# A change to a kernel

A Trainium2 kernel in raw Bass. Each change is traced through the code before it is run; then its result is given, and at the end why.

## The inputs

The reference program's inputs, by name, type and shape:

~~~text
x: float32 [32, 128, 128]
ctx_1024: float32 [32, 128, 128]
L0_attn_w_in: float32 [384, 128]
L0_attn_b_in: float32 [384]
L0_attn_w_out: float32 [128, 128]
L0_attn_b_out: float32 [128]
L0_xattn_wq: float32 [1024, 128]
L0_xattn_wk: float32 [1024, 128]
L0_xattn_wv: float32 [1024, 128]
L0_xattn_wo: float32 [128, 1024]
L0_ffn_up: float32 [8, 256, 128]
L0_ffn_gate: float32 [8, 256, 128]
L0_ffn_down: float32 [8, 128, 256]
L0_ffn_router: float32 [8, 128]
L0_ffn_w_up_s: float32 [256, 128]
L0_ffn_w_gate_s: float32 [256, 128]
L0_ffn_w_down_s: float32 [128, 256]
~~~

## The kernel

This version passes the check below. Parts that the changes do not touch are left out, as marked.

~~~python
from contextlib import ExitStack
import concourse.bass as bass
from concourse import mybir
F32 = mybir.dt.float32
BF16 = mybir.dt.bfloat16
U32 = mybir.dt.uint32
ALU = mybir.AluOpType
ACT = mybir.ActivationFunctionType
AX = mybir.AxisListType
NB = 32
NH = 16
NE = 8
S_SELF = float(8.0 ** -0.5)
S_X = 0.125
CHUNKS = [19, 13]
DEPTH = 4
SINP = [0, 0, 0, 0]
LEAD = {"A": 1.3, "B1": -2.5, "B2": -1, "C": -1.2, "D": 0, "E": 0.15, "F": 0, "tile": 2.4, "rate": 0.5}
TILES = [n + 7 for n in CHUNKS]
NT = sum(TILES)
def on(*args, **kw):
    return args, kw
def op_activation(e, *x, **k):
    return e.activation(*x, **k)
def op_bn_aggr(e, *x, **k):
    return e.bn_aggr(*x, **k)
def op_bn_stats(e, *x, **k):
    return e.bn_stats(*x, **k)
def op_matmul(e, *x, **k):
    return e.matmul(*x, **k)
def op_max(e, *x, **k):
    return e.max(*x, **k)
def op_max_index(e, *x, **k):
    return e.max_index(*x, **k)
def op_memset(e, *x, **k):
    return e.memset(*x, **k)
def op_reciprocal(e, *x, **k):
    return e.reciprocal(*x, **k)
def op_scalar_tensor_tensor(e, *x, **k):
    return e.scalar_tensor_tensor(*x, **k)
def op_tensor_copy(e, *x, **k):
    return e.tensor_copy(*x, **k)
def op_tensor_reduce(e, *x, **k):
    return e.tensor_reduce(*x, **k)
def op_tensor_scalar(e, *x, **k):
    return e.tensor_scalar(*x, **k)
def op_tensor_tensor(e, *x, **k):
    return e.tensor_tensor(*x, **k)
def op_transpose(e, *x, **k):
    return e.transpose(*x, **k)
def op_load_expert(e, at, index_g, index_d):
    at.append(e.value_load(index_g, min_val=0, max_val=7 * 512))
    at.append(e.value_load(index_d, min_val=0, max_val=7 * 256))
def op_matmul_expert(e, out, lhsT, table, at):
    return e.matmul(out, lhsT, table[:, bass.ds(at[0], 512)], start=True, stop=True)
def op_matmul_expert2(e, out, lhs, table, at):
    e.matmul(out, lhs[:, 0, :], table[:, bass.ds(at[1], 128)], start=True, stop=False)
    return e.matmul(out, lhs[:, 1, :], table[:, bass.ds(at[1] + 128, 128)], start=False, stop=True)
def op_dma_start(e, *x):
    return e.dma_start(*x)
def op_scatter(e, out, index, in_):
    return e.indirect_dma_start(out=out, out_offset=bass.IndirectOffsetOnAxis(ap=index, axis=0), in_=in_,
                                in_offset=None)
def op_gather(e, out, in_, index):
    return e.indirect_dma_start(out=out, out_offset=None, in_=in_,
                                in_offset=bass.IndirectOffsetOnAxis(ap=index, axis=0))
def size(ap):
    n = 1
    for k in ap.shape[1:]:
        n *= k
    return n
def pe_ns(fn, x, k):
# ... lines 73 to 80 left out
    if fn is op_transpose:
        return n * (0.84 if w.dtype == F32 else 0.42)
    ns = n / 2.4 * (4 if w.dtype == F32 else 1)
    return ns * {32: 0.35, 64: 0.63}.get(out.shape[0], 1)
def dve_ns(fn, x, k):
    n = max(size(a) for a in (*x[0:2], k.get("out"), k.get("in0")) if hasattr(a, "shape"))
    return (105 if fn is op_reciprocal else 65) + 1.05 * n
def act_ns(fn, x, k):
    return 53 + 0.83 * size(x[0]) + (93 if "accum_out" in k else 0) + (93 if "bias" in k else 0)
def pool_ns(fn, x, k):
    return 210 + (1.98 if size(x[0]) < 512 or x[-1] is ALU.add else 1.55) * size(x[0])
DMA_NS = 2400
def when(toks):
    t = 0
    for k in toks:
        if isinstance(k, Ring):
            s = k.next()
            t = max(t, when(s.free) if s else 1e9)
        elif isinstance(k, (list, set)) or (isinstance(k, tuple) and (not k or isinstance(k[0], tuple))):
            t = max(t, when(k))
        elif k:
            t = max(t, k[2])
    return t
class Queue:
    def __init__(self, sem, cost, lag):
        self.sem, self.n, self.ops, self.seen, self.cost, self.lag, self.clock = sem, 0, [], {}, cost, lag, 0
    def wait(self, *toks):
        for t in toks:
            if t is None:
                continue
            if isinstance(t, list):
                self.wait(*t)
                continue
            sem, val, _ = t
            if self.seen.get(id(sem), 0) < val:
                self.seen[id(sem)] = val
                self.ops.append(lambda e, sem=sem, val=val: e.wait_ge(sem, val))
    def do(self, fn, what, *toks, sig=True):
        self.wait(*toks)
        self.clock = max(self.clock, when(toks)) + self.cost(fn, *what)
        if not sig:
            self.ops.append(lambda e: fn(e, *what[0], **what[1]))
            return None
        self.n += 1
        self.ops.append(lambda e: fn(e, *what[0], **what[1]).then_inc(self.sem, 1))
        return (self.sem, self.n, self.clock + self.lag)
    def dma(self, stream, out, in_, *toks):
        return self.dma_by(op_dma_start, stream, on(out, in_), *toks)
    def dma_by(self, fn, stream, what, *toks):
        self.wait(*toks)
        stream[1] += 16
        self.clock = max(self.clock, when(toks)) + (450 if fn is op_dma_start else 1000)
        self.ops.append(lambda e: fn(e, *what[0]).then_inc(stream[0], 16))
        return (stream[0], stream[1], self.clock + DMA_NS)
class Slot:
    def __init__(self, ap, i):
        self.ap, self.i, self.free, self.held = ap, i, [], False
    def release(self, *toks):
        self.free = list(toks)
        self.held = False
class Ring:
    def __init__(self, aps):
        self.slots, self.at = [Slot(a, i) for i, a in enumerate(aps)], 0
    def next(self):
        n = len(self.slots)
        for i in range(n):
            s = self.slots[(self.at + i) % n]
            if not s.held:
                return s
        return None
    def take(self):
        s = self.next()
        assert s, f"all buffers are held: {self.slots[0].ap}"
        self.at = (s.i + 1) % len(self.slots)
        s.held = True
        return s, s.free
class Banks(Ring):
    def next(self):
        return min((s for s in self.slots if not s.held), key=lambda s: when(s.free), default=None)
def build(nc, A):
    ctx = ExitStack()
    with ctx:
        def sb(name, shape, dt=F32):
            return ctx.enter_context(nc.sbuf_tensor(name, shape, dt))
        def sem(name):
            return ctx.enter_context(nc.semaphore(name))
        def stream(name):
            return [sem(name), 0]
        pe, dve, act, pool, sp = (Queue(sem(f"q_{n}"), cost, lag) for n, cost, lag in (
            ("pe", pe_ns, 200), ("dve", dve_ns, 140), ("act", act_ns, 180), ("pool", pool_ns, 90), ("sp", None, 0)))
        P = ctx.enter_context(nc.psum_tensor("P", [128, 8, 512], F32))
        bank = [P[:, k, :] for k in range(8)]
        ps = Banks(bank)
        ident = sb("ident", [128, 128])
        identb = sb("identb", [128, 128], BF16)
        cos = sb("cos", [128, 128])
        sin = sb("sin", [128, 128])
        mask = sb("mask", [128, 128], BF16)
        iota = sb("iota", [128, 8])
# ... lines 180 to 184 left out
        OH = sb("OH", [128, NB, NE], BF16)
# ... lines 186 to 193 left out
        woutT = sb("woutT", [128, 128])
        wqT = sb("wqT", [128, 8, 128])
        wkT = sb("wkT", [128, 8, 128])
        wvT = sb("wvT", [128, 8, 128])
        woT = sb("woT", [128, 8, 128])
# ... lines 199 to 203 left out
        def staged(parts):
            s, free = stage.take()
            st = stage_stream[(stage.at - 1) % 4]
            for dst, src in parts:
                t = sp.dma(st, dst(s.ap), src, *free)
            return s, t
        stage_stream = [stream(f"d_st{i}") for i in range(4)]
        d_c = stream("d_c")
        for dst, src in ((ident, A["ident"]), (cos, A["cos"]), (sin, A["sin"]), (iota, A["iota"]),
                         (bqk, A["bqk"]), (bv, A["bvb"]),
                         (bo, A["bob"]), (steps, A["steps"]), (tri[:, :, :].rearrange("p a b -> p (a b)"), A["tri"])):
            t_c = sp.dma(d_c, dst[:, :], src)
        t_z = pool.do(op_memset, on(zero[:, :], 0.0))
        t_on = pool.do(op_memset, on(ones[:, :], 1.0))
        d_zero = stream("d_zero")
        t_idb = dve.do(op_tensor_copy, on(identb[:, :], ident[:, :]), t_c)
        t_nh = pool.do(op_memset, on(nhalf[:, :], -0.5))
        maskf, free = stage.take()
        st = stage_stream[(stage.at - 1) % 4]
        t = sp.dma(st, maskf.ap[:, 0, :], A["mask"])
        t_mask = dve.do(op_tensor_copy, on(mask[:, :], maskf.ap[:, 0, :]), t)
        maskf.release(t_mask)
        upf, free = stage.take()
        st = stage_stream[(stage.at - 1) % 4]
        t = sp.dma(st, upf.ap[:, 0, :], A["upper"])
        t_up = dve.do(op_tensor_copy, on(upper[:, :], upf.ap[:, 0, :]), t)
        upf.release(t_up)
        flip = [0]
        def evac(out, in_, *toks):
            flip[0] ^= 1
            if flip[0]:
                return dve.do(op_tensor_copy, on(out, in_), *toks)
            return act.do(op_activation, on(out, in_, ACT.Copy), *toks)
        def turn(s, t, n, outs, rows=128):
            done = []
            for b0 in range(0, n, 4):
                k = min(4, n - b0)
                p, pf = ps.take()
                for j in range(k):
                    tt = pe.do(op_transpose, on(p.ap[:, j * 128:j * 128 + rows],
                                                          s.ap[0:rows, b0 + j, :], ident[0:rows, 0:rows]),
                               t, t_c, *pf, sig=(j == k - 1))
                    pf = []
                ts = []
                for n_, (o, i) in enumerate(outs(b0, k, p.ap)):
                    if n_:
                        flip[0] ^= 1
                    ts.append(evac(o, i, tt))
                p.release(*ts)
                done += ts
                last = tt
            s.release(last)
            return done
        def v3(ap, k):
            return ap[:, 0:k * 128].rearrange("p (a n) -> p a n", a=k)
        W = {}
        def setup_a():
            s, t = staged([(lambda a: a[:, 0:3, :], A["L0_attn_w_in"].rearrange("(a p) d -> p a d", p=128)),
                           (lambda a: a[:, 3, :], A["L0_attn_w_out"])])
            W["a"] = turn(s, t, 4, lambda b0, k, p: [
                (winT[:, 0:256].rearrange("p (j d h) -> p j h d", j=2, d=8),
                 p[:, 0:256].rearrange("p (j h d) -> p j h d", j=2, d=8)),
                (winT[:, 256:384], p[:, 256:384]), (woutT[:, :], p[:, 384:512])])
            yield [ps]
            for name, dst in (("L0_xattn_wk", wkT), ("L0_xattn_wq", wqT)):
                src = A[name].rearrange("(t h f e) d -> h e f t d", t=8, h=2, e=2)
                s, t = staged([(lambda a, q=2 * h + e: a[32 * q:32 * q + 32, :, :], src[h, e])
                               for h in range(2) for e in range(2)])
                W[name] = turn(s, t, 8, lambda b0, k, p, dst=dst: [(dst[:, b0:b0 + 4, :], v3(p, 4))])
                yield [ps]
            s, t = staged([(lambda a: a[:, :, :], A["L0_xattn_wv"].rearrange("(t p) d -> p t d", p=128))])
            W["wv"] = turn(s, t, 8, lambda b0, k, p: [(wvT[:, b0:b0 + 4, :], v3(p, 4))])
            yield [ps]
            s, t = staged([(lambda a: a[:, :, :], A["L0_xattn_wo"].rearrange("o (t p) -> o t p", p=128))])
            W["wo"] = turn(s, t, 8, lambda b0, k, p: [(woT[:, b0:b0 + 4, :], v3(p, 4))])
            yield [ps]
        def setup_f():
# ... lines 281 to 283 left out
            W["f"] = []
            for half in range(2):
                for q, name in ((0, "L0_ffn_gate"), (1, "L0_ffn_up")):
                    src = A[name][4 * half:4 * half + 4].rearrange("e (t p) c -> p (e t) c", p=128)
                    s, t = staged([(lambda a: a[:, :, :], src)])
                    W["f"] += turn(s, t, 8, lambda b0, k, p, q=q, half=half: [
                        (wgu[:, 4 * half + b0 // 2:4 * half + b0 // 2 + 2, 256 * q:256 * q + 256],
                         p[:, :].rearrange("p (e n) -> p e n", e=2))])
                    yield [ps]
                src = A["L0_ffn_down"][4 * half:4 * half + 4].rearrange("e c (t h) -> c e t h", t=2)
                s, t = staged([(lambda a: a[:, :, :].rearrange("p (e t) h -> p e t h", t=2), src)])
                W["f"] += turn(s, t, 8, lambda b0, k, p, half=half: [
                    (wd[:, 4 * half + b0 // 2:4 * half + b0 // 2 + 2, :, :].rearrange("p e t n -> p (e t) n"), v3(p, 4))])
                yield [ps]
            s, t = staged([(lambda a: a[:, 0:2, :], A["L0_ffn_w_gate_s"].rearrange("(t p) c -> p t c", p=128)),
                           (lambda a: a[:, 2:4, :], A["L0_ffn_w_up_s"].rearrange("(t p) c -> p t c", p=128)),
                           (lambda a: a[:, 4:6, :], A["L0_ffn_w_down_s"].rearrange("c (t h) -> c t h", t=2))])
            def outs(b0, k, p):
                if b0 == 0:
                    return [(wgu[:, NE, :], p[:, :])]
                return [(wd[:, NE, :, :], v3(p, 2))]
            W["f"] += turn(s, t, 6, outs)
            yield ()
        xs = Ring([sb(f"x{i}", [128, 128]) for i in range(3)])
        d_x = [stream(f"d_x{i}") for i in range(3)]
        cs = Ring([sb(f"cx{i}", [128, 128]) for i in range(2)])
        d_cx = [stream(f"d_cx{i}") for i in range(2)]
        xab = Ring([sb(f"xab{i}", [128, 128]) for i in range(5)])
# ... lines 312 to 321 left out
        QS = Ring([sb(f"QS{i}", [75, NH, 128], BF16) for i in range(3)])
        KS = [sb(f"KS{i}", [75, NH, 128], BF16) for i in range(3)]
# ... lines 324 to 326 left out
        PS = Ring([sb(f"PS{i}", [128, 4, 128]) for i in range(4)])
# ... lines 328 to 335 left out
        t12 = Ring([sb(f"t12_{i}", [128, 4, 128]) for i in range(4)])
        rot = Ring([sb(f"rot{i}", [128, 2, 8, 128]) for i in range(2)])
        V = Ring([sb(f"V{i}", [128, NH, 64]) for i in range(2)])
        mxs = Ring([sb(f"mxs{i}", [128, 16]) for i in range(2)])
        mx = Ring([sb(f"mx{i}", [128, 16]) for i in range(8)])
        PX = Ring([sb(f"PX{i}", [128, 4, 128]) for i in range(3)])
        PT = Ring([sb(f"PT{i}", [128, 4, 128]) for i in range(3)])
# ... lines 343 to 375 left out
        def load(b, key, ring, st, name):
            s, free = ring.take()
            i = s.i
            loads[key, b] = (s, sp.dma(st[i], s.ap[:, :], A[name][b], *free))
        def norm(x_ap, out, *toks):
            s, free = st6.take()
            a = dve.do(op_bn_stats, on(s.ap[:, 0:6], x_ap), *toks, *free)
            a = dve.do(op_bn_aggr, on(s.ap[:, 6:8], s.ap[:, 0:6]), a)
            a = dve.do(op_tensor_scalar, on(s.ap[:, 8:9], s.ap[:, 7:8], 1e-5, None, ALU.add), a)
            a = pool.do(op_tensor_tensor, on(s.ap[:, 9:10], s.ap[:, 8:9], nhalf[:, :], ALU.pow), a, t_nh)
            yield a
            o, free = out
            a = dve.do(op_tensor_scalar, on(o, x_ap, s.ap[:, 6:7], s.ap[:, 9:10], ALU.subtract, ALU.mult),
                       a, *free)
            s.release(a)
            return a
        def transp(src, dst, toks, ring):
            p, pf = ring.take()
            a = pe.do(op_transpose, on(p.ap[:, 0:128], src, ident[:, :]), *toks, *pf)
            d, df = dst
            c = evac(d, p.ap[:, 0:128], a, *df)
            p.release(c)
            return a, c
        ST = {}
        passed = set()
        def stage_a(b):
# ... lines 402 to 447 left out
            K = KS[i]
            Z = A["z_qk"]
            ts = sp.dma(d_zs[b % 2], Z[b].rearrange("j m p t -> p j m t"), pt.ap[:, :, :, :], a)
            for g in range(3):
                for m in range(3):
                    sp.dma(d_sk[i], Q.ap[24 * g + 8 * m:24 * g + 8 * m + 8, :, :],
                           Z[b, 0, g].rearrange("(d h) t -> d h t", d=8), ts, *Qf)
                td = sp.dma(d_sk[i], K[24 * g:24 * g + 24, :, :],
                            Z[b, 1].rearrange("m (d h) t -> (m d) h t", d=8), ts, t_ks, *Qf)
            pt.release(ts)
            ST["A", b] = (xa, t2, vp, tv, Q, K, td)
        def stage_b1(b):
            xa, t2, vp, tv, Q, K, td = ST["A", b]
            yield [td, ps]
            m, mf = mxs.take()
            for g in range(4):
                p, pf = ps.take()
                for c in range(4):
                    h = 4 * g + c
                    t = pe.do(op_matmul, on(p.ap[:, c * 128:c * 128 + 128], Q.ap[0:72, h, :],
                                                           K[0:72, h, :], start=True, stop=True),
                              td, *pf, sig=(c == 3))
                    pf = []
                yield t
# ... lines 472 to 477 left out
            f = nmf[b % 2]
            a = dve.do(op_tensor_scalar, on(f[:, 0, :], m.ap[:, :], -1.0, None, ALU.mult), t, *nf)
            m.release(a)
            a = dve.do(op_tensor_copy, on(n.ap[:, 0, :], f[:, 0, :]), a)
            a = dve.do(op_tensor_tensor, on(f[:, 1, :], f[:, 0, :], n.ap[:, 0, :], ALU.subtract), a)
            a = dve.do(op_tensor_copy, on(n.ap[:, 1, :], f[:, 1, :]), a)
            a = dve.do(op_tensor_tensor, on(n.ap[:, 2, :], f[:, 1, :], n.ap[:, 1, :], ALU.subtract), a)
            yield [a, ps]
            p, pf = ps.take()
            pb = p.ap[0:48, 0:64].bitcast(BF16)
            a = pe.do(op_transpose, on(pb, n.ap[:, :, :].rearrange("p a h -> p (a h)"), identb[:, :]),
                      a, t_idb, *pf)
            c = act.do(op_activation, on(nmT[b % 2][:, :], pb, ACT.Copy), a, ST.get(("nmT", b % 2)))
            p.release(c)
            n.release(a)
            t = sp.dma(d_zn[b % 2], A["z_nm"][b], nmT[b % 2][:, :], c)
            tn = sp.dma(d_nm[b % 2], Q.ap[72:75, :, :], A["z_nm"][b].rearrange("(j h) t -> j h t", j=3), t)
            ST["nmT", b % 2] = t
            ST["B1", b] = tn
        def stage_b2(b):
            xa, t2, vp, tv, Q, K, td = ST["A", b]
            tn = ST["B1", b]
            yield [tn, ps]
            prev = []
            for g in range(4):
                p, pf = ps.take()
                for c in range(4):
                    h = 4 * g + c
                    t = pe.do(op_matmul, on(p.ap[:, c * 128:c * 128 + 128], K[0:75, h, :], Q.ap[0:75, h, :],
                                            start=True, stop=True), tn, *pf, sig=(c == 3))
                if g == 3:
                    Q.release(t)
                yield t
                s, sf = PS.take()
                te = act.do(op_activation, on(s.ap[:, :, :].rearrange("p h q -> p (h q)"), p.ap, ACT.Exp,
                                              scale=S_SELF), t, *sf)
                p.release(te)
                prev.append((s, te))
                yield [te, ps] if g == 3 else [ps]
            o, of = ps.take()
            for g in range(4):
                s, te = prev[g]
                for c in range(4):
                    h = 4 * g + c
                    tp = pe.do(op_matmul, on(o.ap[32 * c:32 * c + 32, g * 128:(g + 1) * 128], vp.ap[:, h, :],
                                             s.ap[:, c, :], start=True, stop=True), te, tv, *of, sig=(c == 3))
                s.release(tp)
            vp.release(tp)
            ot, otf = oT.take()
            c = act.do(op_activation, on(ot.ap[:, :], o.ap, ACT.Copy), tp, *otf)
            o.release(c)
            passed.add(("b2", b))
            yield [c, ps]
            p, pf = ps.take()
            for g in range(4):
                t = pe.do(op_transpose, on(p.ap[:, g * 128:g * 128 + 128], ot.ap[:, g * 128:g * 128 + 128],
                                                     ident[:, :]), c, *pf, sig=(g == 3))
                pf = []
            ot.release(t)
            pv = p.ap.rearrange("p (h d) -> p h d", h=NH)
            r, rf = rs.take()
            a = dve.do(op_reciprocal, on(r.ap[:, :].rearrange("p (h a) -> p h a", a=1), pv[:, :, 8:9]), t, *rf)
            n, nf = cn.take()
            a = dve.do(op_tensor_tensor, on(n.ap[:, :].rearrange("p (h d) -> p h d", h=NH), pv[:, :, 0:8],
                                                 r.ap[:, :].rearrange("p (h a) -> p h a", a=1).to_broadcast([128, NH, 8]),
                                                 ALU.mult), a, *nf)
            p.release(a)
            r.release(a)
            yield [a, ps]
            nt, ntf = cnT.take()
            tp, c = transp(n.ap[:, :], (nt.ap[:, :], ntf), [a], ps)
            n.release(tp)
            yield [c, ps]
            p, pf = ps.take()
            t = pe.do(op_matmul, on(p.ap[:, 0:128], nt.ap[:, :], woutT[:, :], start=True, stop=True), c, *pf)
            nt.release(t)
            x, xf = x1.take()
            a = dve.do(op_tensor_tensor, on(x.ap[:, :], p.ap[:, 0:128], xa.ap[:, :], ALU.add), t, t2, *xf)
            p.release(a)
            xa.release(a)
            yield a
            l, lf = lnr.take()
            tl = yield from norm(x.ap[:, :], (l.ap[:, :], lf), a)
            yield [tl, ps]
            ct, cf = cT.take()
            tp, c = transp(l.ap[:, :], (ct.ap[:, :], cf), [tl], ps)
            l.release(tp)
            ST["B", b] = (x, a, ct, c)
        def stage_c(b):
            if b + 1 < NB:
                load(b + 1, "c", cs, d_cx, "ctx_1024")
            cx, tcx = loads["c", b]
            yield [tcx, ps]
            xt, xf = cxT.take()
            tp, tk = transp(cx.ap[:, :], (xt.ap[:, :], xf), [tcx, t_c], ps)
            cx.release(tp)
            yield [tk, ps]
            R, Rf = rot.take()
            x, a, ct, tq = ST["B", b]
            tr = []
            for j, src, ts, w, name in ((1, xt, tk, wkT, "L0_xattn_wk"), (0, ct, tq, wqT, "L0_xattn_wq")):
                for half in range(2):
                    p, pf = ps.take()
                    for c in range(4):
                        t = pe.do(op_matmul, on(p.ap[:, c * 128:c * 128 + 128], w[:, 4 * half + c, :],
                                                src.ap[:, :], start=True, stop=True),
                                  ts, W[name], *pf, sig=(c == 3))
                        pf = []
                    if j == 0 and half == 1:
                        ct.release(t)
                    yield [t, t12]
                    T, Tf = t12.take()
                    r = R.ap[:, j, 4 * half:4 * half + 4, :]
                    a1 = dve.do(op_tensor_tensor, on(
                        r, p.ap.rearrange("p (c t) -> p c t", c=4),
                        cos[:, :].rearrange("p (a t) -> p a t", a=1).to_broadcast([128, 4, 128]), ALU.mult), t, *Rf)
                    yield a1
                    for q in range(4):
                        u = q ^ 1
                        t = act.do(op_activation, on(T.ap[32 * q:32 * q + 32, :, :].rearrange("p c t -> p (c t)"),
                                                     p.ap[32 * u:32 * u + 32, :], ACT.Copy), t, a1, *Tf, sig=(q == 3))
                    p.release(t)
                    yield t
                    t = (pool if SINP[2 * j + half] else dve).do(op_tensor_tensor, on(
                        T.ap[:, :, :], T.ap[:, :, :],
                        sin[:, :].rearrange("p (a t) -> p a t", a=1).to_broadcast([128, 4, 128]), ALU.mult), t)
                    yield t
                    t = pool.do(op_tensor_tensor, on(r, r, T.ap[:, :, :], ALU.add), t)
                    T.release(t)
                    tr.append(t)
                    yield [ps]
            v, vf = V.take()
            tv = []
            for half in range(2):
                p, pf = ps.take()
                t = pe.do(op_matmul, on(p.ap, xt.ap[:, :],
                                             wvT[:, 4 * half:4 * half + 4, :].rearrange("p a n -> p (a n)"),
                                             start=True, stop=True), W["wv"], *pf)
                yield t
                c = act.do(op_activation, on(v.ap[:, 8 * half:8 * half + 8, :].rearrange("p h d -> p (h d)"),
                                                  p.ap, ACT.Copy), t, *vf)
                p.release(c)
                tv.append(c)
                yield [ps]
            xt.release(t)
            ST["C", b] = (R, tr, v, tv)
        def stage_d(b):
            R, tr, v, tv = ST["C", b]
            x, tx1, _, _ = ST["B", b]
            yield [tr, ps]
            m, mf = mx.take()
            nb, nbf = mx.take()
            sm, smf = mx.take()
            ri, rif = mx.take()
            hist = {}
            outs = []
            for g in range(7):
                if g < 4:
                    p, pf = ps.take()
                    pe.do(op_matmul, on(p.ap.rearrange("p (c k) -> p c k", c=4), identb[:, :],
                                        mask[:, :].rearrange("p (a k) -> p a k", a=1).to_broadcast([128, 4, 128]),
                                        start=True, stop=False,
                                        skip_group_check=True), t_idb, t_mask, *pf, sig=False)
                    for c in range(4):
                        q = 4 * (g // 2) + c
                        lo = 64 * (g % 2)
                        t = pe.do(op_matmul, on(p.ap[:, c * 128:c * 128 + 128], R.ap[lo:lo + 64, 0, q, :],
                                                R.ap[lo:lo + 64, 1, q, :], start=False, stop=(c == 3),
                                                skip_group_check=True), tr, sig=(c == 3))
                    if g == 3:
                        R.release(t)
                yield [t, ps, oX] if g in (4, 6) else t
                if g < 4:
                    t = dve.do(op_tensor_reduce, on(m.ap[:, 4 * g:4 * g + 4],
                                                    p.ap.rearrange("p (h k) -> p h k", h=4), AX.X, ALU.max), t, *mf)
                    t = dve.do(op_tensor_scalar, on(nb.ap[:, 4 * g:4 * g + 4], m.ap[:, 4 * g:4 * g + 4], -S_X, None,
                                                    ALU.mult), t, *nbf)
                if 3 <= g and (g - 3) % 2:
                    k = g - 3
                    o, of = ps.take()
                    for c in range(4):
                        for u in range(2):
                            pt, to = hist[k - 1 + u]
                            h = 4 * (k - 1) + 2 * c + u
                            tp = pe.do(op_matmul, on(o.ap[64 * u:64 * u + 64, c * 128:c * 128 + 128], v.ap[:, h, :],
                                                     pt.ap[:, c, :], start=True, stop=True), to, tv, *of,
                                       sig=(c == 3 and u == 1))
                    hist[k][0].release(tp)
                    hist[k - 1][0].release(tp)
                    ox, oxf = oX.take()
                    to = evac(ox.ap[:, :, :].rearrange("p h q -> p (h q)"), o.ap, tp, *oxf)
                    o.release(to)
                    outs.append((ox, to))
                yield [t, hist[g - 2][1], ps, PT] if 2 <= g < 6 else t
                if g < 4:
                    e_, ef = PX.take()
                    for c in range(4):
                        h = 4 * g + c
                        te = act.do(op_activation, on(e_.ap[:, c, :], p.ap[:, c * 128:c * 128 + 128], ACT.Exp,
                                                      bias=nb.ap[:, h:h + 1], scale=S_X, accum_out=sm.ap[:, h:h + 1]),
                                    t, *ef, *smf)
                    p.release(te)
                    hist[g] = [e_, te]
                if 1 <= g < 5:
                    k = g - 1
                    e_, t1 = hist[k]
                    t1 = dve.do(op_reciprocal, on(ri.ap[:, 4 * k:4 * k + 4], sm.ap[:, 4 * k:4 * k + 4]), t1, *rif)
                    t1 = pool.do(op_tensor_tensor, on(
                        e_.ap[:, :, :], e_.ap[:, :, :],
                        ri.ap[:, 4 * k:4 * k + 4].rearrange("p (h a) -> p h a", a=1).to_broadcast([128, 4, 128]),
                        ALU.mult), t1)
                    hist[k] = [e_, t1]
                if 2 <= g < 6:
                    n, tn = hist[g - 2]
                    pp, pf = ps.take()
                    for c in range(4):
                        tn = pe.do(op_transpose, on(pp.ap[:, c * 128:c * 128 + 128], n.ap[:, c, :], ident[:, :]),
                                   tn, *pf, sig=(c == 3))
                    n.release(tn)
                    pt, ptf = PT.take()
                    tt = evac(pt.ap[:, :, :].rearrange("p h q -> p (h q)"), pp.ap, tn, *ptf)
                    pp.release(tt)
                    hist[g - 2] = [pt, tt]
                if g == 4:
                    passed.add(("d", b))
# ... lines 703 to 722 left out
        def stage_e(b):
# ... lines 724 to 734 left out
            ST["E", b] = (y, a, et, c)
        def gated(p, T, Tf, H, Hf, t):
            t = act.do(op_activation, on(T.ap[:, 0, :], p.ap[:, 0:256], ACT.Tanh, scale=0.5), t, *Tf)
            t = dve.do(op_scalar_tensor_tensor, on(out=T.ap[:, 1, :], in0=T.ap[:, 0, :], scalar=1.0,
                                                   in1=p.ap[:, 0:256], op0=ALU.add, op1=ALU.mult), t)
            t = dve.do(op_scalar_tensor_tensor, on(out=H.ap[:, :, :].rearrange("p a n -> p (a n)"), in0=T.ap[:, 1, :],
                                                   scalar=0.5, in1=p.ap[:, 256:512], op0=ALU.mult, op1=ALU.mult),
                       t, *Hf)
            p.release(t)
            T.release(t)
            return t
        def stage_f(b):
# ... lines 747 to 751 left out
            U = lgu[b % 2]
# ... lines 753 to 780 left out
        def dispatch(k):
# ... lines 782 to 829 left out
            for b in range(b0, b0 + n + 2):
# ... lines 831 to 833 left out
                if b >= b0 + 2:
                    c, r, tr = rows.pop(0)
                    yield [tr, d]
                    t = pool.dma_by(op_scatter, d_sc[r.i], on(A["z_xs"][k], pos[:, c:c + 1], r.ap[:, :]), tr, d, t_zero)
                    r.release(t)
                    ts.append(t)
                    yield [ers]
            ST["xs", k] = ts[-3:]
            ST["pos", k] = d
        def tile(k, j):
            r0 = 128 * (j - sum(TILES[:k]))
            yield [xst]
# ... lines 846 to 849 left out
            at = []
            pe.do(op_load_expert, on(at, exg[0:1, j:j + 1], exd[0:1, j:j + 1]), ST["ex", k], sig=False)
            xt, xtf = xsT.take()
            tp, t = transp(x.ap[:, :], (xt.ap[:, :], xtf), [t], ps)
            x.release(tp)
            yield [t, ps, hb, th]
            p, pf = ps.take()
            t = pe.do(op_matmul_expert, on(p.ap, xt.ap[:, :], wguf, at), t, *pf)
            xt.release(t)
            T, Tf = th.take()
            H, Hf = hb.take()
            t = gated(p, T, Tf, H, Hf, t)
            yield [t, ps, hT]
            p, pf = ps.take()
            for c in range(2):
                t = pe.do(op_transpose, on(p.ap[:, c * 128:c * 128 + 128], H.ap[:, c, :], ident[:, :]), t, *pf,
                          sig=(c == 1))
            H.release(t)
            G, Gf = hT.take()
            t = evac(G.ap[:, :, :].rearrange("p a n -> p (a n)"), p.ap[:, 0:256], t, *Gf)
            p.release(t)
            yield [t, ps, yst]
# ... lines 872 to 875 left out
            i = y.i
            t = evac(y.ap[:, :], p.ap[:, 0:128], t, *yf)
            p.release(t)
            t = sp.dma(d_yst[i], A["z_ys"][k][r0:r0 + 128, :], y.ap[:, :], t)
            y.release(t)
            ST.setdefault(("ys", k), []).append(t)
        def collect(k):
            b0, n = sum(CHUNKS[:k]), CHUNKS[k]
            got = []
            for b in range(b0, b0 + n + 2):
                if b < b0 + n:
                    yield [yg, ST["ys", k][-3:]]
                    y, yf = yg.take()
                    got.append((b, y, pool.dma_by(op_gather, d_yg[y.i], on(y.ap[:, :], A["z_ys"][k], pos[:, b:b + 1]),
                                                  ST["pos", k], ST["ys", k][-3:], *yf)))
                if b >= b0 + 2:
                    c, y, t = got.pop(0)
                    yield t
                    o, of = xo.take()
                    a = dve.do(op_tensor_tensor, on(o.ap[:, :], y.ap[:, :], xsum[:, c, :], ALU.add), t, ST["F", c],
                               *of)
                    y.release(a)
                    o.release(sp.dma(d_o[o.i], A["out"][c], o.ap[:, :], a))
        def run(g):
            for _ in g:
                pass
        load(0, "x", xs, d_x, "x")
        run(setup_a())
        load(0, "c", cs, d_cx, "ctx_1024")
        for k, n in enumerate(TILES):
            t_zero = sp.dma(d_zero, A["z_xs"][k].rearrange("(j p) d -> p j d", p=128),
                            zero[:, :].rearrange("p (a d) -> p a d", a=1).to_broadcast([128, n, 128]), t_z)
        jobs = {("setup", 0): (0, setup_f, (), [])}
        for b in range(NB):
            jobs["A", b] = (b + LEAD["A"], stage_a, (b,), [("a", b - 1), ("b2", b - 3)])
            jobs["B1", b] = (b + LEAD["B1"], stage_b1, (b,), [("A", b), ("B1", b - 1)])
            jobs["B2", b] = (b + LEAD["B2"], stage_b2, (b,), [("B1", b), ("b2", b - 1), ("C", b - 3), ("D", b - 4)])
            jobs["C", b] = (b + LEAD["C"], stage_c, (b,), [("B2", b), ("C", b - 1), ("D", b - 2)])
            jobs["D", b] = (b + LEAD["D"], stage_d, (b,), [("C", b), ("d", b - 1), ("setup", 0)])
            jobs["E", b] = (b + LEAD["E"], stage_e, (b,), [("D", b), ("E", b - 1), ("F", b - 2)])
            jobs["F", b] = (b + LEAD["F"], stage_f, (b,), [("E", b), ("F", b - 1)])
        for k, n in enumerate(CHUNKS):
            b0, t0, T = sum(CHUNKS[:k]), sum(TILES[:k]), TILES[k]
            jobs["dispatch", k] = (b0 + n, dispatch, (k,), [("F", b0 + n - 1), ("collect", k - 1)])
            for j in range(T):
                jobs["tile", t0 + j] = (b0 + n + LEAD["tile"] + LEAD["rate"] * j, tile, (k, t0 + j),
                                        [("dispatch", k), ("tile", t0 + j - DEPTH)])
            jobs["collect", k] = (b0 + n + 12, collect, (k,), [("tile", t0 + T - 1 - u) for u in range(DEPTH)])
        todo, live = list(jobs), []
        while todo or live:
            for j in list(todo):
                prio, f, args, before = jobs[j]
                if all(q[1] < 0 or q in passed for q in before):
                    live.append([(), prio, j, f(*args)])
                    todo.remove(j)
            live.sort(key=lambda v: (max(when([v[0]]) - pe.clock, 0), v[1], v[2]))
            v = live[0]
            assert when([v[0]]) < 1e9, [u[2] for u in live]
            try:
                v[0] = next(v[3])
            except StopIteration:
                live.pop(0)
                passed.add(v[2])
        for st in d_o:
            sp.wait((st[0], st[1], 0))
        block = ctx.enter_context(nc.Block())
        for name, q in (("sync", sp), ("tensor", pe), ("vector", dve), ("scalar", act), ("gpsimd", pool)):
            def body(eng, q=q):
                for op in q.ops:
                    op(eng)
            {"sync": block.sync, "tensor": block.tensor, "vector": block.vector, "scalar": block.scalar,
             "gpsimd": block.gpsimd}[name](body)
_INS = ['x', 'ctx_1024', 'L0_attn_w_in', 'L0_attn_b_in', 'L0_attn_w_out', 'L0_attn_b_out', 'L0_xattn_wq',
        'L0_xattn_wk', 'L0_xattn_wv', 'L0_xattn_wo', 'L0_ffn_up', 'L0_ffn_gate', 'L0_ffn_down', 'L0_ffn_router',
        'L0_ffn_w_up_s', 'L0_ffn_w_gate_s', 'L0_ffn_w_down_s']
def kernel(**inputs):
# ... lines 952 to 955 left out
    freqs = (f(1.0) / f(10000.0) ** (np.arange(0, 64, 2, dtype=f) / f(64))).astype(f)
    ang = np.arange(128, dtype=f)[:, None] * freqs[None, :]
    c, s = np.cos(ang).astype(f).T, np.sin(ang).astype(f).T
    i, j = np.arange(128)[:, None], np.arange(128)[None, :]
    band = np.where((j <= i) & (j >= i - 32), f(0), f(-1e30)).astype(f)
    arrays = {n: np.ascontiguousarray(inputs[n]) for n in _INS}
    arrays["ident"] = np.eye(128, dtype=f)
    arrays["cos"] = np.concatenate([c] * 4)
    arrays["sin"] = np.concatenate([-s, s, -s, s])
    arrays["mask"] = band
    arrays["iota"] = np.tile(np.arange(8, dtype=f), (128, 1))
    arrays["steps"] = np.tile(np.arange(32, dtype=f) * f(128), (128, 1))
    arrays["tri"] = np.tile(np.tril(np.ones((8, 8), f), -1).reshape(1, 64), (128, 1))
# ... lines 969 to 974 left out
    A = {n: nc.dram_tensor(f"in_{n}", a.shape, mybir.dt.from_np(a.dtype), kind="ExternalInput").ap()
         for n, a in arrays.items()}
    A["out"] = nc.dram_tensor("out_0", (32, 128, 128), F32, kind="ExternalOutput").ap()
    A["z_qk"] = nc.dram_tensor("z_qk", (32, 2, 3, 128, 128), BF16, kind="Internal").ap()
    A["z_nm"] = nc.dram_tensor("z_nm", (32, 48, 128), BF16, kind="Internal").ap()
    A["z_e"] = nc.dram_tensor("z_e", (32, 128, 128), F32, kind="Internal").ap()
    A["z_xs"] = [nc.dram_tensor(f"z_xs{i}", (n * 128, 128), F32, kind="Internal").ap() for i, n in enumerate(TILES)]
    A["z_ys"] = [nc.dram_tensor(f"z_ys{i}", (n * 128, 128), F32, kind="Internal").ap() for i, n in enumerate(TILES)]
# ... lines 983 to 986 left out
~~~

## The check

Each version is built for the chip and then run in the instruction-level simulator with its race detector on. The run must end, and the outputs must be finite and agree with the reference within bounds. A version can fail by a data race, a semaphore race, a deadlock, NaN or inf, wrong values, a read of memory that it has not written, or a refusal by the build. The simulator fills memory that was never written with NaN and refuses most reads of bytes that still belong to an earlier tile.

## Change 1, to the kernel above

~~~diff
--- before.py
+++ after.py
@@ -15,7 +15,7 @@
 CHUNKS = [19, 13]
 DEPTH = 4
 SINP = [0, 0, 0, 0]
-LEAD = {"A": 1.3, "B1": -2.5, "B2": -1, "C": -1.2, "D": 0, "E": 0.15, "F": 0, "tile": 2.4, "rate": 0.5}
+LEAD = {"A": 1.3, "B1": -2.5, "B2": -1, "C": -1.2, "R": [-1.2, -1.2, -1.2, -1.2], "D": 0, "E": 0.15, "F": 0, "tile": 2.4, "rate": 0.5}
 TILES = [n + 7 for n in CHUNKS]
 NT = sum(TILES)
 def on(*args, **kw):
@@ -572,40 +572,7 @@
             tp, tk = transp(cx.ap[:, :], (xt.ap[:, :], xf), [tcx, t_c], ps)
             cx.release(tp)
             yield [tk, ps]
-            R, Rf = rot.take()
-            x, a, ct, tq = ST["B", b]
-            tr = []
-            for j, src, ts, w, name in ((1, xt, tk, wkT, "L0_xattn_wk"), (0, ct, tq, wqT, "L0_xattn_wq")):
-                for half in range(2):
-                    p, pf = ps.take()
-                    for c in range(4):
-                        t = pe.do(op_matmul, on(p.ap[:, c * 128:c * 128 + 128], w[:, 4 * half + c, :],
-                                                src.ap[:, :], start=True, stop=True),
-                                  ts, W[name], *pf, sig=(c == 3))
-                        pf = []
-                    if j == 0 and half == 1:
-                        ct.release(t)
-                    yield [t, t12]
-                    T, Tf = t12.take()
-                    r = R.ap[:, j, 4 * half:4 * half + 4, :]
-                    a1 = dve.do(op_tensor_tensor, on(
-                        r, p.ap.rearrange("p (c t) -> p c t", c=4),
-                        cos[:, :].rearrange("p (a t) -> p a t", a=1).to_broadcast([128, 4, 128]), ALU.mult), t, *Rf)
-                    yield a1
-                    for q in range(4):
-                        u = q ^ 1
-                        t = act.do(op_activation, on(T.ap[32 * q:32 * q + 32, :, :].rearrange("p c t -> p (c t)"),
-                                                     p.ap[32 * u:32 * u + 32, :], ACT.Copy), t, a1, *Tf, sig=(q == 3))
-                    p.release(t)
-                    yield t
-                    t = (pool if SINP[2 * j + half] else dve).do(op_tensor_tensor, on(
-                        T.ap[:, :, :], T.ap[:, :, :],
-                        sin[:, :].rearrange("p (a t) -> p a t", a=1).to_broadcast([128, 4, 128]), ALU.mult), t)
-                    yield t
-                    t = pool.do(op_tensor_tensor, on(r, r, T.ap[:, :, :], ALU.add), t)
-                    T.release(t)
-                    tr.append(t)
-                    yield [ps]
+            ST["cx", b] = (xt, tk)
             v, vf = V.take()
             tv = []
             for half in range(2):
@@ -619,10 +586,50 @@
                 p.release(c)
                 tv.append(c)
                 yield [ps]
-            xt.release(t)
-            ST["C", b] = (R, tr, v, tv)
+            ST["C", b] = (v, tv, t)
+        def stage_r(i):
+            b, j, half = i // 4, 1 - i % 4 // 2, i % 2
+            if j:
+                src, ts = ST["cx", b]
+                w, name = wkT, "L0_xattn_wk"
+            else:
+                _, _, src, ts = ST["B", b]
+                w, name = wqT, "L0_xattn_wq"
+            yield [ts, ps, rot] if i % 4 == 0 else [ts, ps]
+            if i % 4 == 0:
+                ST["rot", b] = (*rot.take(), [])
+            R, Rf, tr = ST["rot", b]
+            p, pf = ps.take()
+            for c in range(4):
+                t = pe.do(op_matmul, on(p.ap[:, c * 128:c * 128 + 128], w[:, 4 * half + c, :],
+                                        src.ap[:, :], start=True, stop=True),
+                          ts, W[name], *pf, sig=(c == 3))
+            if half == 1:
+                src.release(t, ST["C", b][2] if j else None)
+            passed.add(("r", i))
+            yield t
+            r = R.ap[:, j, 4 * half:4 * half + 4, :]
+            a1 = dve.do(op_tensor_tensor, on(
+                r, p.ap.rearrange("p (c t) -> p c t", c=4),
+                cos[:, :].rearrange("p (a t) -> p a t", a=1).to_broadcast([128, 4, 128]), ALU.mult), t, *Rf)
+            yield [a1, t12]
+            T, Tf = t12.take()
+            for q in range(4):
+                u = q ^ 1
+                t = act.do(op_activation, on(T.ap[32 * q:32 * q + 32, :, :].rearrange("p c t -> p (c t)"),
+                                             p.ap[32 * u:32 * u + 32, :], ACT.Copy), t, a1, *Tf, sig=(q == 3))
+            p.release(t)
+            yield t
+            t = (pool if SINP[i % 4] else dve).do(op_tensor_tensor, on(
+                T.ap[:, :, :], T.ap[:, :, :],
+                sin[:, :].rearrange("p (a t) -> p a t", a=1).to_broadcast([128, 4, 128]), ALU.mult), t)
+            yield t
+            t = pool.do(op_tensor_tensor, on(r, r, T.ap[:, :, :], ALU.add), t)
+            T.release(t)
+            tr.append(t)
         def stage_d(b):
-            R, tr, v, tv = ST["C", b]
+            v, tv, _ = ST["C", b]
+            R, _, tr = ST["rot", b]
             x, tx1, _, _ = ST["B", b]
             yield [tr, ps]
             m, mf = mx.take()
@@ -909,9 +916,13 @@
         for b in range(NB):
             jobs["A", b] = (b + LEAD["A"], stage_a, (b,), [("a", b - 1), ("b2", b - 3)])
             jobs["B1", b] = (b + LEAD["B1"], stage_b1, (b,), [("A", b), ("B1", b - 1)])
-            jobs["B2", b] = (b + LEAD["B2"], stage_b2, (b,), [("B1", b), ("b2", b - 1), ("C", b - 3), ("D", b - 4)])
-            jobs["C", b] = (b + LEAD["C"], stage_c, (b,), [("B2", b), ("C", b - 1), ("D", b - 2)])
-            jobs["D", b] = (b + LEAD["D"], stage_d, (b,), [("C", b), ("d", b - 1), ("setup", 0)])
+            jobs["B2", b] = (b + LEAD["B2"], stage_b2, (b,), [("B1", b), ("b2", b - 1), ("R", 4 * b - 9), ("D", b - 4)])
+            jobs["C", b] = (b + LEAD["C"], stage_c, (b,), [("C", b - 1), ("r", 4 * b - 7), ("D", b - 2)])
+            for i in range(4):
+                jobs["R", 4 * b + i] = (b + LEAD["R"][i], stage_r, (4 * b + i,),
+                                        [("B2" if i > 1 else "C", b), ("r", 4 * b + i - 1), ("d", b - 2)])
+            jobs["D", b] = (b + LEAD["D"], stage_d, (b,), [("C", b), *(("R", 4 * b + i) for i in range(4)), ("d", b - 1),
+                                                           ("setup", 0)])
             jobs["E", b] = (b + LEAD["E"], stage_e, (b,), [("D", b), ("E", b - 1), ("F", b - 2)])
             jobs["F", b] = (b + LEAD["F"], stage_f, (b,), [("E", b), ("F", b - 1)])
         for k, n in enumerate(CHUNKS):
~~~

### Trace

1. The diff, hunk by hunk.
 - `LEAD` gains `"R"`, a list of four priorities.
 - `stage_c` loses `rot.take()`, the four K and Q projections with their rotations, and the use of `t12`; it stores `ST["cx", b] = (xt, tk)`.
 - The end of `stage_c` loses `xt.release(t)`; `ST["C", b]` becomes `(v, tv, t)`.
 - New `stage_r(i)` does one projection quarter: a PSUM bank, slots of `rot` and `t12`, semaphores of pe, dve, act and pool.
 - `stage_d` reads `v, tv` from `ST["C", b]` and `R, tr` from `ST["rot", b]`.
 - The job table: B2 waits for `("R", 4b-9)`, C for `("r", 4b-7)` instead of `("B2", b)`, four R jobs are added, and D waits for all of them.

2. Index arithmetic in `stage_r`. `j = 1 - i % 4 // 2` parses as 1 - ((i%4)//2). i=0: b=0, j=1, half=0. i=1: j=1, half=1. i=2: j=0, half=0. i=3: j=0, half=1. i=62: b=15, j=0, half=0. i=127: b=31, j=0, half=1. K comes first and then Q, as in the removed loop. `SINP[i % 4]` orders its entries differently from `SINP[2 * j + half]`, but all four are 0, so the sine product stays on dve.

3. Does each name exist before its read? `ST["cx", b]` is written in C b; R 4b and 4b+1 list `("C", b)`. `ST["B", b]` is written at the end of B2 b; R 4b+2 and 4b+3 list `("B2", b)`. `ST["rot", b]` is made by i%4==0 before `passed.add(("r", i))`, and each successor needs that mark. D lists C b and all four R jobs, so `tr` holds four tokens. B2 precedes D through R 4b+2. All names are present.

4. The `rot` ring has 2 slots. R 4b needs `("d", b-2)`, marked at g==4, after `R.release(t)` at g==3, so only b-1 can hold a slot, and the yield names `rot` as well. Each quarter's cosine product waits on `*Rf`, the last score matmul of the former user. The Trainium skill (TensorE page) says matmuls start and complete in program order, so that token covers the earlier score matmuls. Closed by `t, *Rf`.

5. `t12` with several R jobs alive. R i+1 may start once R i has queued its matmuls, so more than one T can be held. The take follows `yield [a1, t12]`, and the driver asserts `when([v[0]]) < 1e9` before resuming, so a free slot exists at that moment. A holder of T asks for no ring until its release, so these jobs do not form a cycle among themselves. Other users of `t12` may sit in the omitted part of `stage_a`.

6. Releases. At i=1, `src.release(t, ST["C", b][2])` gives the xt slot both its last K matmul and its last V matmul; C b is complete then, so the third entry exists. At i=3 the list is `[t, None]`; `Queue.wait` skips None and `when` ignores it. C b requires `("r", 4b-7)`, which is quarter 1 of b-2: C 2 needs r 1, C 31 needs r 117. Two xt slots can then be held at once; the size of `cxT` is in omitted lines. For `ct`, B2 b requires R 4b-9 = 4(b-3)+3, the quarter that releases ct of b-3, the same reach as the former `("C", b-3)`. V has 2 slots and C b still needs D b-2.

7. Data order inside one quarter. PE matmuls signal t, dve multiplies by cos after t, act copies the swapped quarters after t and a1, so act and dve do not read the bank together; `p.release(t)` carries the act token, which itself follows a1. Then dve multiplies T, and pool adds after that. Each link passes its token. The matmuls name `ts` and `W[name]`. This block is ordered.

8. Now the waits that left `stage_c` with the removed block. The removed K matmuls were queued with `ts, W[name], *pf`, and `ts` was `tk` for `src = xt`. They stood on the pe queue before the V matmuls, so PE had executed the wait for `tk` by then. The remaining sequence is: `tp, tk = transp(cx.ap[:, :], (xt.ap[:, :], xf), [tcx, t_c], ps)`, `yield [tk, ps]`, `ST["cx", b] = (xt, tk)`, then the unchanged V matmul reading `xt.ap[:, :]` with only `W["wv"], *pf`. Does anything make PE wait for the evacuation that writes xt?

9. Candidates for that wait. `yield [tk, ps]` feeds only `when`, a build-time estimate; it appends no `wait_ge`. `W["wv"]` holds setup evacuations, older than tk. `pf` is the free list of the bank from `Banks.next`, which takes the smallest estimated free time; the bank released with tk was released last, so with other banks idle it is not chosen. PE's own transpose precedes the matmul, but xt is written by dve or act, and PE queue order says nothing about those engines.

10. First trip, b=0. C 0 now has prerequisites `("C", -1)`, `("r", -7)`, `("D", -2)`, all negative, so it is live at once, beside A 0 and `setup_f`. Its transpose writes a bank and an `evac` on dve or act (by `flip`) writes xt, say with queue value N. The V matmul waits for setup values below N. Another job's PE instruction could wait for value ≥ N on that same engine in between; `setup_f` transposes wait on stage DMAs and on the oldest free banks, which points to older values. Nothing in the dependency structure supplies N. PE can then read xt while, or before, the evacuation writes it. For b=0 the slot has not been written at all, so a read of memory that it has not written could be reported too, but the underlying event is an unordered write and read.

11. Middle and last trips. For b=15 the same two instructions recur, with B1, B2 and D traffic interleaved; an unrelated wait may sometimes cover tk, by accident of the schedule. For b=31 fewer jobs remain. One uncovered instance in 32 is enough. R 4b does wait for tk, but it starts only after C b finishes, so its wait stands behind both V matmuls on the pe queue.

12. Weighing. Rotation order, slot counts visible in print and the release tokens hold up. The lost wait on `tk` before the V matmul is the finding: xt in SBUF, writer dve or act, reader PE, no semaphore between them. The unseen size of `cxT` is a lesser doubt. The race detector is expected to report the unordered pair, most likely at the first block; a read of memory that it has not written is the secondary way it could surface.

Verdict before the run: it fails with a data race (chance of passing: 5 in 100).

### Result

The version failed with a data race.

~~~text
RaceCondition: Single-core race (core 0)
WRITE(cxT1) without proper synchronization with prior op READ(cxT1) which is PE instruction #82, but this WRITE is only synchronized with PE instructions through #73.
Prior Instruction I-1322 :  PE Matmult wait:S[q_act]>=9 out=[dt.float32@P_set+3072:[[4096, 128], [1, 512]]] in=[dt.float32@wvT_set:[[1024, 128], [1, 512]], dt.float32@cxT1_set:[[128, 128], [1, 128]]] start_tensor_calc=True stop_tensor_calc=True tile_size=(128, 128) tile_position=(0, 0)  update:S[q_pe]++1
Current Instruction I-13307 : ACT Activation wait:S[q_pe]>=22 out=[dt.float32@cxT1_set:[[128, 128], [1, 128]]] in=[dt.float32@P_set:[[4096, 128], [1, 128]], 0, 1, 0] func=ActivationFunctionType.Copy  update:S[q_act]++1
~~~

## Trying a fix

Steps 8 and 9 found this. PE #82, a V matmul, read cxT1 after waiting only for q_act>=9; the ACT copy producing tk waits for q_pe>=22, covering PE through #73, and wrote afterwards. The V matmul itself must wait for tk.

~~~diff
--- before.py
+++ after.py
@@ -580,5 +580,5 @@
                 t = pe.do(op_matmul, on(p.ap, xt.ap[:, :],
                                              wvT[:, 4 * half:4 * half + 4, :].rearrange("p a n -> p (a n)"),
-                                             start=True, stop=True), W["wv"], *pf)
+                                             start=True, stop=True), tk, W["wv"], *pf)
                 yield t
                 c = act.do(op_activation, on(v.ap[:, 8 * half:8 * half + 8, :].rearrange("p h d -> p (h d)"),
~~~

Both V matmuls now name `tk`, so PE waits for the dve or act copy into xt before its first read, in every block. The K and Q projections stay in `stage_r`. `tk` is queued earlier in build order, so the wait adds no cycle. The slot's release already names the last K and V matmuls. What remains is a fault in left-out lines, such as a ring's size or another reader of the changed `ST` entries; that risk looks small. Chance of passing: 90 in 100.

The patched version passed the check.

The run confirms that the wait on `tk` was the missing link. It does not test a chip, on which the patched version was not run. The patch cures the fault; `Queue.wait` skips the token on the second V matmul as already seen. It keeps the R jobs. "waiting only for q_act>=9" holds for the wait printed on #82; PE had executed earlier waits.

## Why change 1 failed

The deciding rule is in the code and the Trainium skill's big-picture page: engines run in parallel and only semaphores order them, and a `yield` adds no `wait_ge`. Before the change the K matmuls, earlier on the PE queue with `ts` equal to `tk`, made PE wait for `tk` before the V matmuls too. A chip could multiply stale xt (not run).

The trace in hindsight. Steps 8 and 9 decided it, and step 10 held that nothing in the dependency structure supplies the wait. Step 12's guess, "most likely at the first block", is likely off: C 0 takes slot 0, so cxT1 belongs to C 1 if the names start at 0. Step 6 left the size of `cxT` open because its line is left out; the message shows a slot cxT1 but not the total. Step 5's remark on `t12` in `stage_a` also rested on unseen lines. The trace named no second fault, and the patched version met none in the check.

To carry over. When instructions move out of a queue's sequence into a later job, list the tokens they waited on, and check that each instruction left behind on that engine still has a wait for every access of another engine that it must follow, on itself or earlier on its queue; a `yield` on the token is not a wait.
